# A change to a kernel

A Trainium2 kernel in raw Bass. Each change is traced through the code before it is run; then its result is given, and at the end why.

## The inputs

From the reference program:

~~~python
kernel_name = 'mk_vit_tower_d2_tok_img256_r4_3d72ec'
~~~

The reference program's inputs, by name, type and shape:

~~~text
x: float32 [64, 1, 64, 64]
L0_tok_W: float32 [64, 64]
L0_tok_b: float32 [64]
L0_attn_w_qkv: float32 [64, 192]
L0_attn_b_qkv: float32 [192]
L0_attn_w_proj: float32 [64, 64]
L0_attn_b_proj: float32 [64]
L0_attn_rel_pos_bias: float32 [8, 127]
L0_ffn_W_gat: float32 [64, 16]
L0_ffn_att_src: float32 [4, 4]
L0_ffn_att_dst: float32 [4, 4]
L0_ffn_b_gat: float32 [16]
L0_ffn_ln_gamma: float32 [16]
L0_ffn_ln_beta: float32 [16]
L0_ffn_W1: float32 [4, 64, 128]
L0_ffn_b1: float32 [4, 128]
L0_ffn_W2: float32 [4, 128, 64]
L0_ffn_b2: float32 [4, 64]
L0_ffn_edge_index: int32 [2, 262144]
L1_attn_Wq: float32 [64, 64]
L1_attn_bq: float32 [64]
L1_attn_Wk: float32 [64, 64]
L1_attn_bk: float32 [64]
L1_attn_Wv: float32 [64, 64]
L1_attn_bv: float32 [64]
L1_attn_Wl: float32 [64, 64]
L1_attn_bl: float32 [64]
L1_attn_gamma: float32 [64]
L1_attn_beta: float32 [64]
L1_ffn_gamma: float32 [64]
L1_ffn_beta: float32 [64]
L1_ffn_Wr: float32 [64, 8]
L1_ffn_br: float32 [8]
L1_ffn_W1: float32 [8, 64, 128]
L1_ffn_b1: float32 [8, 128]
L1_ffn_W2: float32 [8, 128, 64]
L1_ffn_b2: float32 [8, 64]
~~~

## The kernel

This version passes the check below. Parts that the changes do not touch are left out, as marked.

~~~python
import math
from contextlib import ExitStack
import concourse.bass as bass
from concourse import mybir
F32 = mybir.dt.float32
BF16 = mybir.dt.bfloat16
F16 = mybir.dt.float16
I32 = mybir.dt.int32
ALU = mybir.AluOpType
ACT = mybir.ActivationFunctionType
AX = mybir.AxisListType
P = 128
# ... lines 13 to 23 left out
EC = EDGES // P
EPS = 1e-5
GCH = 8
CCH = 24
REAL_TAKES = ((0, 256, 16), (256, 256, 4), (512, 512, 3), (1024, 1024, 2))
REAL_POOL = 8 * sum(n for _, _, n in REAL_TAKES)
RC = 160
LAST_TAKES = ((0, 512, 11), (512, 1024, 7))
LC = 672
XC = EC + 8
GX = 2
REST = EC + 1536 + REAL_POOL + RC
PER = RC // TILES
ROOM = PER * P
FOUND_CHUNKS = RC // GCH
RCH = 2 * PER
RCHUNKS = RC // RCH
PREFIX_STEP, MOVE_STEP, MOVES, RING = 9, 15, 2, 6
TURN_STEP = MOVE_STEP + FOUND_CHUNKS // MOVES + 1
def reach(j):
    share = 16384 / P / TILES
    first, last = GCH * j, GCH * j + GCH
    low = (last + 4.3 * math.sqrt(last)) / share
    high = (first - 4.3 * math.sqrt(first + 1)) / share
    return max(0, math.floor(TILES - low)), min(TILES - 1, math.floor(TILES - max(0, high))) + 1
def columns(t):
    chunks = [j for j in range(FOUND_CHUNKS) if reach(j)[0] <= t < reach(j)[1]]
    return GCH * chunks[0], GCH * chunks[-1] + GCH
REACH = max(b - a for a, b in map(reach, range(FOUND_CHUNKS)))
# ... lines 53 to 56 left out
NV = GH * (GE + 1)
def twice(eng, n, body):
    body(0, 0, True)
    body(1, 1, True)
    with eng.Fori(1, n // 2) as i:
# ... lines 62 to 68 left out
def equal(eng, out, index, values):
    pairs, n = out.shape[1], out.shape[2]
    return eng.tensor_tensor(out, bc_at(index[:, 0:n], 1, pairs),
                             bc_at(values.rearrange("p (c x) -> p c x", x=2), 2, n), ALU.is_equal)
def weighted_by(eng, out, onehot, values):
    return eng.tensor_tensor(out, onehot, bc_at(values.rearrange("p (c x) -> p c x", x=2), 2, out.shape[2]), ALU.mult)
# ... lines 75 to 83 left out
class Stage:
# ... lines 85 to 94 left out
    def __exit__(self, *exc):
        self.ctx.close()
        numbers = sorted(s.num for s in self.signals)
        while numbers:
            n = 1
            while n < len(numbers) and numbers[n] == numbers[0] + n:
# ... lines 101 to 107 left out
def allocate_constants(mem, a, k):
# ... lines 109 to 137 left out
    def row(v):
# ... lines 139 to 141 left out
    loads = [
        (k.wqkv[0:D, :], a["L0_attn_w_qkv"]), (k.wqkv[D:D + 1, :], row(a["L0_attn_b_qkv"])),
        (k.wproj[0:D, :], a["L0_attn_w_proj"]), (k.wproj[D:D + 1, :], row(a["L0_attn_b_proj"])),
# ... lines 145 to 151 left out
    for x in range(2):
        half = slice(x * D, (x + 1) * D)
# ... lines 154 to 171 left out
    for n, (w, b) in enumerate((("Wq", "bq"), ("Wk", "bk"), ("Wv", "bv"), ("Wl", "bl"))):
        loads += [(k.wl1[0:D, n, :], a[f"L1_attn_{w}"]), (k.wl1[D:D + 1, n, :], row(a[f"L1_attn_{b}"]))]
    return loads
def tokenize(nc, mem, a, k, h, xT_all, edges, lists, loads):
# ... lines 176 to 193 left out
    cut, turned, copied, mapped, saved = (
        mem.sem(f"patch_{x}") for x in ("cut", "turned", "copied", "mapped", "saved"))
    with nc.Block() as block:
# ... lines 197 to 212 left out
        def _(pool):
# ... lines 214 to 229 left out
            pool.iota(k.iota_lo[:], [[1, P]], base=0, channel_multiplier=0,
# ... lines 231 to 246 left out
        def _(pe):
# ... lines 248 to 250 left out
            for c in range(n):
# ... lines 252 to 257 left out
                ins.then_inc(turned, 1)
# ... lines 259 to 272 left out
        def _(act):
            for c in range(n):
                act.wait_ge(turned, c + 1)
# ... lines 276 to 282 left out
        def _(dve):
            def take(c):
                dve.wait_ge(loaded[c], 16)
                if c > 1:
                    dve.wait_ge(turned, c - 1)
# ... lines 288 to 313 left out
def normalize(nc, mem, k, h, xn, xT, call, projections, weight=None, out=None, affine=None,
              beside=None, halves=None, offset=None):
    s, xc, sq, xs, pT, pj = k.ln_s, xn, k.big, k.ln_xs, k.ln_pT, k.ln_pj
    step, centered, squared, summed, rooted, inverted, scaled, turned, evacuated, mapped, saved = k.ln_sems
# ... lines 318 to 320 left out
    with nc.Block() as block:
        @block.vector
        def _(dve):
            def center(g):
                part = slice(8 * g, 8 * g + 8)
                dve.tensor_reduce(s[:, 0, part], h[:, part, :], AX.X, ALU.add).then_inc(step, 1)
                dve.wait_ge(step, steps + 2 * g + 1)
                dve.tensor_scalar(s[:, 1, part], s[:, 0, part], 1.0 / D, None, ALU.mult).then_inc(step, 1)
                dve.wait_ge(step, steps + 2 * g + 2)
                dve.tensor_tensor(xc[:, part, :], h[:, part, :], bc(s[:, 1, part], D), ALU.subtract)\
                    .then_inc(centered, 1)
            def square_sum(g):
                part = slice(8 * g, 8 * g + 8)
                dve.wait_ge(squared, groups + g + 1)
                dve.tensor_reduce(s[:, 2, part], sq[:, part, :], AX.X, ALU.add).then_inc(summed, 1)
            def invert(g):
                part = slice(8 * g, 8 * g + 8)
                dve.wait_ge(rooted, groups + g + 1)
                dve.reciprocal(s[:, 4, part], s[:, 3, part]).then_inc(inverted, 1)
# ... lines 340 to 360 left out
        def _(pool):
            for c in range(n):
                pool.wait_ge(inverted, groups + c // 2 + 1)
                if c > 1:
                    pool.wait_ge(turned, chunks + c - 1)
                part = slice(4 * c, 4 * c + 4)
                pool.tensor_tensor(xs[c % 2][:], xc[:, part, :], bc(s[:, 4, part], D), ALU.mult)\
                    .then_inc(scaled, 1)
        @block.scalar
        def _(act):
            def evacuate(c):
                act.wait_ge(turned, chunks + c + 1)
# ... lines 373 to 378 left out
            for g in range(G + 3):
                if g < G:
                    part = slice(8 * g, 8 * g + 8)
                    act.wait_ge(centered, groups + g + 1)
                    act.activation(sq[:, part, :], xc[:, part, :], ACT.Square).then_inc(squared, 1)
                if 0 < g <= G:
                    part = slice(8 * g - 8, 8 * g)
                    act.wait_ge(summed, groups + g)
                    act.activation(s[:, 3, part], s[:, 2, part], ACT.Sqrt, bias=k.eps[:, 0:1], scale=1.0 / D)\
# ... lines 388 to 392 left out
        def _(pe):
            def project(c):
# ... lines 395 to 397 left out
                for t in range(4):
                    if halves is None:
                        tile = slice((4 * c + t) * P, (4 * c + t + 1) * P)
                        ins = pe.matmul(pj[c % 2][:, t, 0:N], xT[:, tile], weight)
                    else:
                        half, x = slice(t % 2 * D, (t % 2 + 1) * D), t // 2
# ... lines 404 to 406 left out
            for c in range(n):
# ... lines 408 to 414 left out
                ins.then_inc(turned, 1)
                if N and c > 0:
                    project(c - 1)
            if N:
                project(n - 1)
def window_attention(nc, mem, k, xT, h, edges, lists):
    qk = [mem.sb(f"wa_qk{b}", [P, 2, WIN]) for b in range(2)]
    kbd = [mem.sb(f"wa_kbd{b}", [P, NH, WIN]) for b in range(2)]
    vbd = [mem.sb(f"wa_vbd{b}", [P, 2, NH // 2, 2, HD + 1]) for b in range(2)]
    sc = [mem.sb(f"wa_scores{b}", [P, NH, WIN]) for b in range(2)]
    pr = [mem.sb(f"wa_probs{b}", [P, NH, WIN]) for b in range(2)]
    prT = [mem.sb(f"wa_probsT{b}", [P, NH // 2, P]) for b in range(2)]
    mx = [mem.sb(f"wa_max{b}", [P, NH]) for b in range(2)]
    rs = [mem.sb(f"wa_rsum{b}", [P, NH]) for b in range(2)]
    o = [mem.sb(f"wa_o{b}", [P, D]) for b in range(2)]
    oT = [mem.sb(f"wa_oT{b}", [D + 1, P]) for b in range(2)]
    qkv_ps = [mem.ps("wa_qkv_ps", [P, 512])] * 2
    edges.stage(mem)
    s_ps = [mem.ps(f"wa_s_ps{b}", [P, NH, WIN]) for b in range(2)]
    t_ps = [mem.ps(f"wa_t_ps{b}", [P, NH // 2, P]) for b in range(2)]
    o_ps = [mem.ps(f"wa_o_ps{b}", [P, 512]) for b in range(2)]
    names = ("qkv_done", "qk_ready", "kbd_ready", "v0_ready", "vbd_ready", "scores_done", "biased",
             "max_done", "shifted", "exp_done", "rsum_done", "probs_turned", "probsT_ready",
             "o_done", "o_scaled", "o_turned", "oT_ready", "proj_done", "added", "zeroed", "ones")
    (qkv_done, qk_ready, kbd_ready, v0_ready, vbd_ready, scores_done, biased, max_done, shifted,
     exp_done, rsum_done, probs_turned, probsT_ready, o_done, o_scaled, o_turned, oT_ready,
     proj_done, added, zeroed, ones) = (mem.sem("wa_" + x) for x in names)
    n = TILES
    OW = 2 * (HD + 1)
    with nc.Block() as block:
        @block.sync
        def _(sp):
            edges.store_lo(sp)
        @block.gpsimd
        def _(pool):
            def keys(c, b, first):
                pool.wait_ge(qk_ready, c + 1)
                if not first:
                    pool.wait_ge(scores_done, c - 1)
                pool.tensor_tensor(kbd[b][:], bc_at(qk[b][:, 1, :], 1, NH),
                                   bc(k.headmask[:, 0, :], WIN), ALU.mult).then_inc(kbd_ready, 1)
            def shift(c, b):
                pool.wait_ge(max_done, c + 1)
                pool.tensor_tensor(sc[b][:], sc[b][:], bc(mx[b][:], WIN), ALU.subtract).then_inc(shifted, 1)
            for b in range(2):
# ... lines 460 to 472 stand in the diff
                if c:
                    pe.wait_ge(qk_ready, c)
                    pe.wait_ge(vbd_ready, c)
                pe.sem_inc(k.pe_passed, 1)
                for r in range(2):
                    half = xT[:, c * P + r * WIN:c * P + (r + 1) * WIN]
                    for j in range(2):
                        pe.matmul(qkv_ps[b][r * D:(r + 1) * D, j * WIN:(j + 1) * WIN],
                                  k.wqkv[:, j * D:(j + 1) * D], half)
                for r in range(2):
                    window = xT[:, c * P + r * WIN:c * P + (r + 1) * WIN]
                    for t in range(2):
                        out = qkv_ps[b][t * WIN:(t + 1) * WIN, 2 * D + r * (D // 2):2 * D + (r + 1) * (D // 2)]
                        ins = pe.matmul(out.rearrange("s (g d) -> s g d", d=HD), window,
                                        k.wqkv[:, 2 * D:3 * D].rearrange("k (g t d) -> k t g d", t=2, d=HD)[:, t])
                ins.then_inc(qkv_done, 1)
            def scores(c, b, first):
                pe.wait_ge(qk_ready, c + 1)
                pe.wait_ge(kbd_ready, c + 1)
                if not first:
                    pe.wait_ge(biased, c - 1)
                pe.sem_inc(k.pe_passed, 1)
                for r in range(2):
                    half = slice(r * D, (r + 1) * D)
                    ins = pe.matmul(s_ps[b][half], qk[b][half, 0, :], kbd[b][half])
                ins.then_inc(scores_done, 1)
            def turn(c, b, first):
                pe.wait_ge(exp_done, c + 1)
                if not first:
                    pe.wait_ge(probsT_ready, c - 1)
                for g in range(NH // 2):
                    ins = pe.transpose(t_ps[b][:, g, :], pr[b][:, 2 * g:2 * g + 2, :], k.ident[:])
                ins.then_inc(probs_turned, 1)
            def values(c, b, first):
                pe.wait_ge(probsT_ready, c + 1)
                pe.wait_ge(vbd_ready, c + 1)
                if not first:
                    pe.wait_ge(added, c - 1)
                for r in range(2):
                    for g in range(NH // 2):
                        ins = pe.matmul(o_ps[b][r * WIN:(r + 1) * WIN, OW * g:OW * (g + 1)],
                                        prT[b][:, g, r * WIN:(r + 1) * WIN], vbd[b][:, r, g])
                ins.then_inc(o_done, 1)
            def turn_out(c, b):
                pe.wait_ge(o_scaled, c + 1)
                pe.sem_inc(k.pe_passed, 1)
# ... lines 519 to 548 left out
        def _(act):
# ... lines 550 to 556 left out
            def values(c, b, first):
# ... lines 558 to 560 left out
                for t in range(2):
                    half = slice(t * WIN, (t + 1) * WIN)
# ... lines 563 to 569 left out
            def turned(c, b, first):
# ... lines 571 to 577 left out
            def step(c, b, first=False, start=False, end=False, last=False):
                turned(c, b, first)
# ... lines 580 to 593 left out
            with act.Fori(1, n // 2 - 1) as i:
# ... lines 595 to 600 left out
        def _(dve):
# ... lines 602 to 624 left out
                                  o_ps[b][:, 256:256 + D], ALU.add).then_inc(added, 1)
            for b in range(2):
                dve.memset(vbd[b][:], 0.0).then_inc(zeroed, 1)
            dve.wait_ge(zeroed, 2)
            for b in range(2):
                for x in range(2):
                    dve.memset(vbd[b][x * WIN:(x + 1) * WIN, :, :, x, HD:HD + 1], 1.0).then_inc(ones, 1)
                dve.memset(oT[b][D:D + 1, :], 1.0).then_inc(ones, 1)
            for b in range(2):
                bias(b, b, True)
            for c in range(n):
                b = c % 2
                edges.now = c
                for _ in range(3):
                    next(lists, None)
                scale(c, b, c < 2)
                if c > 0:
                    add(c - 1, 1 - b)
                if c + 2 < n:
                    bias(c + 2, b, False)
            add(n - 1, 1)
class EdgeLists:
    def __init__(self, mem, nc):
        self.scratch = mem.sb("edge_scratch", [P, 3 * EC + REST])
        self.src, self.dst = (self.scratch[:, x * EC:x * EC + EC].bitcast(I32) for x in range(2))
        self.keys, self.other = mem.sb("edge_keys", [P, EC]), mem.sb("edge_other", [P, EC])
        self.lasts = self.scratch[:, 2 * EC:3 * EC]
        self.rest = self.scratch[:, 3 * EC:3 * EC + REST]
        self.more, self.eight = mem.sb("edge_more", [P, XC]), mem.sb("edge_eight", [P, 8])
        self.last_found = mem.sb("last_found", [P, LC])
        self.digits = [self.scratch[:, x * LC:x * LC + LC].bitcast(I32) for x in range(2)]
        self.last_lo, self.last_hi = mem.sb("last_dst_lo", [P, LC], BF16), mem.sb("last_dst_hi", [P, LC], BF16)
        self.counts, self.before = mem.sb("found_counts", [P, TILES]), mem.sb("found_before", [P, TILES])
        self.low, self.high = mem.sb("reach_low", [P, RC]), mem.sb("reach_high", [P, RC])
        self.lower, self.iota16 = mem.sb("lower_partitions", [P, P]), mem.sb("iota_fp16", [P, P], F16)
        self.iota_rep = mem.sb("iota_fp16_twice", [P, P, 2], F16)
        self.iota_p = mem.sb("iota_partition", [P, 1])
        self.src_index = mem.sb("slot_src_index", [P, RC], I32)
        self.slot_lo, self.slot_lo16 = mem.sb("slot_dst_lo", [P, RC]), mem.sb("slot_dst_lo16", [P, RC], F16)
        self.loT = mem.sb("slot_dst_lo_T", [P, 2, P], BF16)
        self.found = mem.sb("edge_found", [P, RC])
        self.onehot = mem.sb("slot_onehot", [P, RCHUNKS, PER, P, 2], BF16)
        self.lo_dram = nc.dram_tensor("slot_lo_dram", (RC, P), BF16, kind="Internal").ap()
        self.stat, self.top = mem.sb("edge_stat", [P, 2]), mem.sb("edge_top", [P, 2])
# ... lines 669 to 678 stand in the diff
    def load(self, sp, edges):
        edges = edges.rearrange("a (p c) -> a p c", p=P)
        sp.dma_start(self.src, edges[0]).then_inc(self.loaded, 16)
        sp.dma_start(self.dst, edges[1]).then_inc(self.loaded, 16)
    def stage(self, mem):
        self.bank = mem.ps("edge_bank", [P, 512])
        room = self.scratch[:, 2 * LC:2 * LC + 10 * RC]
        self.ints = [room[:, x * RC:(x + 1) * RC].bitcast(I32) for x in range(3)]
        self.floats = [room[:, x * RC:(x + 1) * RC] for x in range(3, 8)]
        self.slot = [room[:, x * RC:(x + 1) * RC].bitcast(I32) for x in range(8, 10)]
        room = self.onehot[:].rearrange("p c i q j -> p (c i q j)")
        self.match = room[:, 0:TILES * SPAN].rearrange("p (t c) -> p t c", t=TILES)
        row, col = GCH * P, GCH * 2 * REACH * PER
        self.to_row = [room[:, b * row:(b + 1) * row].bitcast(F16).rearrange("p (c q x) -> p c q x", c=GCH // 2, x=2)
                       for b in range(RING)]
        room = room[:, RING * row:]
# ... lines 695 to 702 stand in the diff
            low, high = reach(j)
            part = slice(GCH * j, GCH * j + GCH)
            pool.memset(self.low[:, part], float(low)).then_inc(self.filled, 1)
            pool.memset(self.high[:, part], float(high)).then_inc(self.filled, 1)
        pool.iota(self.iota16[:], [[1, P]], base=0, channel_multiplier=0,
                  allow_small_or_imprecise_dtypes=True).then_inc(self.filled, 1)
        pool.iota(self.iota_p[:], [[1, 1]], base=0, channel_multiplier=1,
                  allow_small_or_imprecise_dtypes=True).then_inc(self.filled, 1)
        pool.memset(self.lower[:], 1.0).then_inc(self.filled, 1)
        pool.wait_ge(self.filled, 2 * FOUND_CHUNKS + 3)
        pool.affine_select(self.lower[:], self.lower[:], [[1, P]], ALU.is_gt, 0.0, base=0,
                           channel_multiplier=-1).then_inc(self.filled, 1)
        pool.tensor_copy(self.iota_rep[:], bc(self.iota16[:], 2)).then_inc(self.filled, 1)
    def after(self, dve, ins):
        ins.then_inc(self.step, 1)
        self.done += 1
        dve.wait_ge(self.step, self.done)
    def halve(self, dve, source, low, high):
        n = source.shape[1] // 2
        dve.tensor_tensor(low, source[:, 0:n], source[:, n:2 * n], ALU.min).then_inc(self.step, 1)
        self.done += 1
        self.after(dve, dve.tensor_tensor(high, source[:, 0:n], source[:, n:2 * n], ALU.max))
    def largest(self, dve, out, source):
        self.after(dve, dve.max(out, source))
        self.after(dve, dve.match_replace(source, out, source, 0.0))
    def form(self, dve, k):
        A, B, L = self.keys[:], self.other[:], self.lasts
        rest = self.rest
        dve.wait_ge(self.loaded, 32)
        self.after(dve, dve.tensor_scalar(A, self.src, float(M - 1), 1.0, ALU.min, ALU.add))
        self.after(dve, dve.scalar_tensor_tensor(B, self.dst, float(M), A, ALU.mult, ALU.add))
        yield
        self.after(dve, dve.scalar_tensor_tensor(B, self.dst, float(M), B, ALU.is_lt, ALU.mult))
        yield
        self.after(dve, dve.scalar_tensor_tensor(L, A, float(M), B, ALU.is_equal, ALU.mult))
        yield
        self.after(dve, dve.tensor_tensor(A, B, L, ALU.subtract))
        yield
        half, quarter = self.scratch[:, 0:EC // 2], self.scratch[:, EC // 2:EC // 4 * 3]
        self.halve(dve, A, rest[:, 1024:2048], half)
        yield
        self.halve(dve, half, rest[:, 512:1024], quarter)
        self.halve(dve, quarter, rest[:, 256:512], rest[:, 0:256])
# ... lines 746 to 752 left out
        at = 0
        for start, width, passes in REAL_TAKES:
            for i in range(passes):
                self.largest(dve, pool[:, at:at + 8], rest[:, start:start + width])
                at += 8
# ... lines 758 to 765 left out
        dve.wait_ge(self.filled, 2 * FOUND_CHUNKS + 5)
# ... lines 767 to 777 left out
        for t in range(TILES):
            x, y = columns(t)
            dve.tensor_scalar(self.match[:, t, 0:y - x], bucket[:, x:y], float(t + 1), 0.0, ALU.is_equal, ALU.add,
                              accum_out=self.counts[:, t:t + 1]).then_inc(self.bucketed, 1)
            if t % 8 == 7:
                yield
        assert self.now < PREFIX_STEP, self.now
        takes = [(start, width) for start, width, passes in LAST_TAKES for _ in range(passes)]
        took = 0
        def take_last():
            nonlocal took
            if took < len(takes):
                start, width = takes[took]
                x = 512 + 8 * took
                self.largest(dve, self.last_found[:, x:x + 8], rest[:, EC + start:EC + start + width])
                took += 1
        while self.now < PREFIX_STEP + 2:
            take_last()
            yield
        dve.wait_ge(self.prefixed, 1)
        self.after(dve, dve.tensor_copy(self.before[:], self.bank[:, 2 * RC:2 * RC + TILES]))
        for t in range(TILES):
            x, y = columns(t)
            self.after(dve, dve.scalar_tensor_tensor(index[:, x:y], self.match[:, t, 0:y - x],
                                                     self.before[:, t:t + 1], index[:, x:y], ALU.mult, ALU.add))
            if t % 8 == 7:
                yield
        self.after(dve, dve.scalar_tensor_tensor(inside, index, float(ROOM), inside, ALU.is_lt, ALU.mult))
        self.after(dve, dve.tensor_tensor(weight, self.found[:], inside, ALU.mult))
        self.after(dve, dve.tensor_tensor(rest[:, REST - RC:REST], self.found[:], weight, ALU.subtract))
        self.after(dve, dve.tensor_copy(node, index))
        self.after(dve, dve.tensor_scalar(src, node, 7, None, ALU.arith_shift_right))
        self.after(dve, dve.tensor_scalar(node, node, P - 1, None, ALU.bitwise_and))
        yield
        self.after(dve, dve.tensor_tensor(hi, hi, self.low[:], ALU.subtract))
        row16, col16, high16, low16 = self.move16
        self.after(dve, dve.scalar_tensor_tensor(col16, hi, float(PER), src, ALU.mult, ALU.add))
        self.after(dve, dve.scalar_tensor_tensor(index, node, 1.0, inside, ALU.add, ALU.mult))
        self.after(dve, dve.tensor_scalar(row16, index, -1.0, None, ALU.add))
        self.after(dve, dve.tensor_scalar(src, key, 511, None, ALU.bitwise_and))
        self.after(dve, dve.tensor_copy(low16, src))
        self.after(dve, dve.tensor_scalar(src, key, 9, 1023, ALU.arith_shift_right, ALU.bitwise_and))
        self.after(dve, dve.tensor_scalar(high16, src, 1.0, None, ALU.add))
        yield
# ... lines 822 to 839 stand in the diff
            yield
        slots = self.bank[:, 0:2 * RC].rearrange("p (x c) -> p x c", x=2)
        entry, digit = self.slot
        dve.wait_ge(self.moved, FOUND_CHUNKS)
        self.after(dve, dve.tensor_scalar(entry, slots[:, 0], -1.0, None, ALU.add))
        self.after(dve, dve.tensor_scalar(digit, entry, 7, None, ALU.bitwise_and))
        self.after(dve, dve.scalar_tensor_tensor(self.src_index[:], digit, 512.0, slots[:, 1], ALU.mult, ALU.add))
        self.after(dve, dve.tensor_scalar(weight, slots[:, 0], 0.0, 512.0, ALU.is_equal, ALU.mult))
        self.after(dve, dve.tensor_tensor(self.src_index[:], self.src_index[:], weight, ALU.add))
        self.after(dve, dve.tensor_scalar(digit, entry, 3, None, ALU.arith_shift_right))
        dve.tensor_copy(self.slot_lo[:], digit).then_inc(self.decoded, 1)
        dve.tensor_copy(self.slot_lo16[:], digit).then_inc(self.decoded, 1)
        dve.wait_ge(self.decoded, 2)
        yield
        while self.now < TURN_STEP + 4:
            take_last()
            yield
        turned = self.bank[:, 0:2 * P].rearrange("p (x q) -> p x q", x=2)
        dve.wait_ge(self.turned, 1)
        dve.tensor_copy(self.loT[:, 0, :], turned[:, 0]).then_inc(self.turned_out, 1)
        dve.tensor_copy(self.loT[0:RC - P, 1, :], turned[0:RC - P, 1]).then_inc(self.turned_out, 1)
        yield
        for c in range(RCHUNKS):
            part = self.slot_lo16[:, RCH * c:RCH * c + RCH]
            equal(dve, self.onehot[:, c], self.iota_rep[:], part).then_inc(self.onehot_ready, 1)
            if c % 2 == 1:
                yield
        while took < len(takes):
            take_last()
            yield
        self.after(dve, dve.memset(self.last_found[:, 512 + 8 * took:LC], 0.0))
        self.after(dve, dve.tensor_scalar(self.more[:, 0:EC], rest[:, 0:EC], 0.0, 0.0, ALU.is_gt, ALU.add,
                                          accum_out=self.stat[:, 0:1]))
        yield
        self.after(dve, dve.tensor_scalar(self.more[:, 0:REST - EC], rest[:, EC:REST], 0.0, 0.0, ALU.is_gt, ALU.add,
                                          accum_out=self.stat[:, 1:2]))
        dve.tensor_tensor(self.stat[:, 0:1], self.stat[:, 0:1], self.stat[:, 1:2], ALU.add).then_inc(self.counted, 1)
        yield
        node, digit = self.digits
        self.after(dve, dve.tensor_scalar(node, self.last_found[:], 1.0 / M, -1.0, ALU.mult, ALU.add))
        self.after(dve, dve.tensor_scalar(digit, node, 7, None, ALU.arith_shift_right))
        self.after(dve, dve.tensor_copy(self.last_hi[:], digit))
        yield
# ... lines 883 to 888 stand in the diff
            pe.wait_ge(self.bucketed, TILES)
            pe.matmul(self.bank[:, 2 * RC:2 * RC + TILES], self.lower[:], self.counts[:]).then_inc(self.prefixed, 1)
        if c == MOVE_STEP:
            pe.wait_ge(self.move_ready, 1)
            pe.matmul(self.bank[:, 0:2 * RC], k.zero_mm[:, 0:P], k.zero_mm[:, 0:2 * RC], start=True, stop=False,
                      skip_group_check=True)
# ... lines 895 to 901 stand in the diff
                                    stop=j == FOUND_CHUNKS - 1, skip_group_check=True)
                ins.then_inc(self.moved, 1)
        if c == TURN_STEP + 2:
            pe.wait_ge(self.decoded, 2)
            pe.transpose(self.bank[:, 0:P], self.slot_lo[:, 0:P], k.ident[:])
            pe.transpose(self.bank[0:RC - P, P:2 * P], self.slot_lo[:, P:RC], k.ident[:]).then_inc(self.turned, 1)
    def store_lo(self, sp):
        sp.wait_ge(self.turned_out, 2)
        sp.dma_start(self.lo_dram[0:P, :], self.loT[:, 0, :]).then_inc(self.lo_stored, 16)
        sp.dma_start(self.lo_dram[P:RC, :], self.loT[0:RC - P, 1, :]).then_inc(self.lo_stored, 16)
    def reduce_counts(self, pool):
        pool.wait_ge(self.counted, 1)
        pool.partition_all_reduce(self.top[:, 0:1], self.stat[:, 0:1], P, bass.bass_isa.ReduceOp.max)\
            .then_inc(self.reduced, 1)
    def find_more(self, dve):
        lim, limits = self.lim, self.limits
        dve.wait_ge(self.reduced, 1)
        self.after(dve, dve.tensor_scalar(lim[:, 0:1], self.top[:, 0:1], 7.0, None, ALU.add))
        self.after(dve, dve.tensor_scalar(lim[:, 1:2], self.top[:, 0:1], float(GX - 1), None, ALU.add))
        self.after(dve, dve.tensor_scalar(lim[:, 0:1], lim[:, 0:1], 3, None, ALU.arith_shift_right))
        sh = GX.bit_length() - 1
        self.after(dve, dve.tensor_scalar(lim[:, 1:2], lim[:, 1:2], sh, None, ALU.arith_shift_right))
        self.after(dve, dve.tensor_scalar(limits[:], lim[:], 1.0, None, ALU.max))
        trips = dve.value_load(self.limits[0:1, 0:1], min_val=1, max_val=XC // 8)
        rest = self.rest
        with dve.Fori(0, trips) as i:
            eight = self.eight[:]
            dve.max(eight, rest).then_inc(self.found_more, 1)
            dve.wait_ge(self.found_more, 3 * i + 1)
            dve.sem_inc(self.passed, 1)
            dve.match_replace(rest, eight, rest, 0.0).then_inc(self.found_more, 1)
            dve.tensor_copy(self.more[:, bass.ts(i, 8)], eight).then_inc(self.found_more, 1)
            dve.wait_ge(self.found_more, 3 * i + 3)
def graph_router(nc, mem, a, k, hg, edges, lists, xT, ys, gates):
    W = GH * GE
    srow, drow = mem.sb("src_rows", [P, TILES, NSRC]), mem.sb("dst_rows", [P, TILES, NDST])
    srow_dram = nc.dram_tensor("src_rows_dram", (M + 1, NSRC), F32, kind="Internal").ap()
    drow_dram = nc.dram_tensor("dst_rows_dram", (M, NDST), F32, kind="Internal").ap()
    last, counts = mem.sb("last_row", [P, NSRC]), mem.sb("last_counts", [P, TILES])
    nobody = mem.sb("nobody_row", [1, NSRC])
    table = mem.sb("dst_table", [P, TILES, 3, NDST], BF16)
    e = mem.sb("router_e", [P, 3, TILES, GH])
    mx, top = mem.sb("src_max", [P, GH]), mem.sb("src_top", [P, GH])
    own = mem.sb("own_values", [P, TILES, GH, GE + 1])
# ... lines 946 to 964 left out
    room = edges.rest[:, GX * TILES * NV:]
    hs = [room[:, b * 512:(b + 1) * 512] for b in range(2)]
    room, n = room[:, 1024:], RCH * NV
    val = [room[:, b * n:(b + 1) * n].rearrange("p (c h e) -> p c h e", c=RCH, h=GH) for b in range(2)]
    left = room[:, 2 * n:3 * n].rearrange("p (c v) -> p c v", c=RCH)
    room = room[:, 3 * n:].bitcast(BF16)
    parts = [room[:, b * 3 * n:(b + 1) * 3 * n].rearrange("p (c s v) -> p c s v", c=RCH, s=3) for b in range(2)]
    room = edges.scratch[:, 0:3 * EC].bitcast(BF16)
    wide, narrow = P * CCH, TILES * CCH
    clo = [room[:, b * wide:(b + 1) * wide].rearrange("p (c q x) -> p c q x", c=CCH // 2, x=2) for b in range(2)]
    room = room[:, 3 * wide:]
    chi = [room[:, b * narrow:(b + 1) * narrow].rearrange("p (c q x) -> p c q x", c=CCH // 2, x=2) for b in range(2)]
    iota_twice = room[:, 2 * narrow:2 * narrow + 2 * P].rearrange("p (q x) -> p q x", x=2)
# ... lines 978 to 984 left out
    room = room[:, 3 * narrow:].bitcast(F32)
    xolo = room[:, 0:GX * P].rearrange("p (c q) -> p c q", c=GX)
    xohi = room[:, GX * P:GX * (P + TILES)].rearrange("p (c q) -> p c q", c=GX)
# ... lines 988 to 1011 left out
    with nc.Block() as block:
        @block.vector
        def _(dve):
            done = 0
            def after(ins):
                nonlocal done
                ins.then_inc(step, 1)
                done += 1
                dve.wait_ge(step, done)
# ... lines 1021 to 1056 left out
            def count(c):
# ... lines 1058 to 1060 left out
                part = slice(CCH * c, CCH * c + CCH)
                equal(dve, clo[q], iota_twice, edges.last_lo[:, part]).then_inc(clo_ready, 1)
                equal(dve, chi[q], iota_twice, edges.last_hi[:, part]).then_inc(chi_ready, 1)
# ... lines 1064 to 1067 left out
            def more(i):
                def follow(ins, at):
                    ins.then_inc(more_step, 1)
                    dve.wait_ge(more_step, 10 * i + at)
# ... lines 1072 to 1085 left out
                dve.sem_inc(more_shifted, 1)
# ... lines 1087 to 1139 left out
            for c in range(RCHUNKS):
# ... lines 1141 to 1152 left out
                if c == MIDDLE:
                    with dve.Fori(0, trips) as i:
# ... lines 1155 to 1158 left out
        def _(pool):
# ... lines 1160 to 1173 left out
            for c in range(1, RCHUNKS):
                gather(c)
                if c == MIDDLE:
# ... lines 1177 to 1179 left out
                    with pool.Fori(0, trips) as i:
                        pool.wait_ge(more_keyed, 2 * i + 2)
                        pool.sem_inc(k.pool_passed, 1)
# ... lines 1183 to 1190 left out
        def _(sp):
# ... lines 1192 to 1203 left out
            sp.wait_ge(edges.lo_stored, 32)
# ... lines 1205 to 1212 left out
        def _(act):
# ... lines 1214 to 1222 left out
            for c in range(RCHUNKS):
# ... lines 1224 to 1227 left out
                if c == MIDDLE:
                    act.wait_ge(edges.found_more, 3)
                    trips = act.value_load(edges.limits[0:1, 1:2], min_val=1, max_val=XC // GX)
                    with act.Fori(0, trips) as i:
# ... lines 1232 to 1234 left out
        def _(pe):
            def fetch(c):
# ... lines 1237 to 1240 left out
                for j in range(RCH):
                    x = RCH * c + j
                    ins = pe.matmul(dst_ps[b][:, j].rearrange("p s f -> p (s f)"), lo_row[c % 2][:, j * P:(j + 1) * P],
                                    table[:, 2 * c + j // PER].rearrange("p s f -> p (s f)"))
                ins.then_inc(dst_done, 1)
            def sums(c):
                b = c % 2
                pe.wait_ge(parts_ready, c + 1)
                for j in range(RCH):
                    ins = pe.matmul(sum_ps[b][:, j // PER].rearrange("p s v -> p (s v)"),
                                    edges.onehot[:, c, j // 2, :, j % 2], parts[b][:, j].rearrange("p s v -> p (s v)"),
                                    start=j % PER == 0, stop=j % PER == PER - 1)
# ... lines 1253 to 1274 left out
            for part in (acc[:, 0, 0:HALF], acc[:, 1, 0:HALF], count_acc, count_sum):
                pe.matmul(part, k.zero_mm[:, 0:P], k.zero_mm[:, 0:part.shape[1]], start=True, stop=False,
# ... lines 1277 to 1280 left out
            for c in range(RCHUNKS):
# ... lines 1282 to 1291 left out
                if c == MIDDLE:
                    pe.wait_ge(edges.found_more, 3)
                    trips = pe.value_load(edges.limits[0:1, 1:2], min_val=1, max_val=XC // GX)
                    with pe.Fori(0, trips) as i:
# ... lines 1296 to 1306 left out
            for part in (acc[:, 0, 0:HALF], acc[:, 1, 0:HALF], count_acc, count_sum):
                ins = pe.matmul(part, k.zero_mm[:, 0:P], k.zero_mm[:, 0:part.shape[1]], start=False, stop=True,
# ... lines 1309 to 1311 left out
    room = edges.onehot[:].rearrange("p c i q j -> p (c i q j)").bitcast(F32)
    agg, nrm, sq = (room[:, x * TILES * W:(x + 1) * TILES * W].rearrange("p (t f) -> p t f", f=W) for x in range(3))
# ... lines 1314 to 1319 left out
    with nc.Block() as block:
        @block.vector
        def _(dve):
            done = 0
            def after(ins):
                nonlocal done
                ins.then_inc(fstep, 1)
                done += 1
                dve.wait_ge(fstep, done)
# ... lines 1329 to 1334 left out
            for half in range(2):
                part = own[:, half * 16:(half + 1) * 16].rearrange("p t h e -> p (t h e)")
                after(dve.tensor_tensor(part, part, acc[:, half, 0:HALF], ALU.add))
# ... lines 1338 to 1361 left out
    with nc.Block() as block:
        @block.vector
        def _(dve):
            top.shift(dve)
            for _ in top.choose(dve, slice(0, TILES)):
# ... lines 1367 to 1370 left out
class TopTwo:
# ... lines 1372 to 1379 left out
    def after(self, dve, ins):
        ins.then_inc(self.step, 1)
        self.done += 1
        dve.wait_ge(self.step, self.done)
    def shift(self, dve):
        self.after(dve, dve.tensor_reduce(self.s[:, 0], self.scores[:], AX.X, ALU.max))
        dve.tensor_tensor(self.z[:], self.scores[:], bc(self.s[:, 0], self.E), ALU.subtract).then_inc(self.shifted, 1)
# ... lines 1387 to 1409 left out
def combine(nc, mem, k, ys, gates, h):
# ... lines 1411 to 1419 left out
    split, zeroed, turned, copied, spread, gated, folded, added = (
        mem.sem("combine_" + x) for x in ("split", "zeroed", "turned", "copied", "spread", "gated", "folded", "added"))
    with nc.Block() as block:
# ... lines 1423 to 1455 left out
        def _(act):
            for c in range(n):
                act.wait_ge(turned, c + 1)
# ... lines 1459 to 1462 left out
        def _(pe):
            def turn(c):
                if c > 1:
                    pe.wait_ge(copied, c - 1)
                pe.transpose(g_ps[c % 2][:], parts[:, 4 * c:4 * c + 4].rearrange("p t j e -> p (t j e)"), k.ident[:])\
                  .then_inc(turned, 1)
# ... lines 1469 to 1496 left out
def experts(nc, mem, k, x2, logits, gates, h, out):
# ... lines 1498 to 1501 left out
    part = [mem.sb(f"gate_part{j}", [P, TILES, E], BF16) for j in range(3)]
# ... lines 1503 to 1519 left out
    with nc.Block() as block:
        @block.tensor
        def _(pe):
            def hidden(u):
# ... lines 1524 to 1526 left out
                for a in range(2):
                    half = slice(a * D, (a + 1) * D)
# ... lines 1529 to 1583 left out
        def _(act):
# ... lines 1585 to 1590 left out
            def turned(i):
# ... lines 1592 to 1606 left out
            for u in range(UNITS):
# ... lines 1608 to 1610 left out
                if u == 0:
                    turned(0)
                elif e == E - 2 and i + 1 < UNITS // E:
                    turned(i + 1)
                gate(u)
        @block.vector
        def _(dve):
            def weigh(u):
                e = u % E
                dve.wait_ge(y_done, u + 1)
                dve.wait_ge(G_ready, u + 1)
                if u > 1:
                    dve.wait_ge(added, u - 1)
                dve.scalar_tensor_tensor(tmp[u % 2][:], y_ps[u % 2][:], k.b2_cols[:, e:e + 1], G[u % 2][:], ALU.add,
                                         ALU.mult).then_inc(weighted, 1)
# ... lines 1626 to 1629 left out
            def form_gates(i):
                tiles = slice(8 * i, 8 * i + 8)
                yield from top.choose(dve, tiles)
                source = gates[:, tiles]
                for j in range(3):
                    dve.tensor_copy(part[j][:, tiles], source).then_inc(split, 1)
                    dve.wait_ge(split, 8 * i + 3 * j + 1)
                    dve.tensor_copy(parts[:, tiles, j, :], part[j][:, tiles]).then_inc(split, 1)
                    if j < 2:
                        dve.tensor_tensor(rest[:, tiles], source, part[j][:, tiles], ALU.subtract).then_inc(split, 1)
# ... lines 1640 to 1643 left out
            top.shift(dve)
            for _ in form_gates(0):
                pass
            for u in range(UNITS):
                i, e = divmod(u, E)
                weigh(u)
# ... lines 1650 to 1676 left out
        def _(sp):
            tokens = out.rearrange("(t r) s d -> (r s) t d", r=2)
            for i in range(4):
                sp.wait_ge(summed, 2 * i + 2)
                tiles = slice(i * TILES // 4, (i + 1) * TILES // 4)
                sp.dma_start(tokens[:, tiles, :], h[:, tiles, :]).then_inc(stored, 16)
            sp.wait_ge(stored, 64)
def image_attention(nc, mem, k, xT, yT, stats):
# ... lines 1685 to 1697 left out
    names = ("x_ready", "qk_done", "v_done", "qk_ready", "v_ready", "scores_done", "max_done", "shifted", "exp_done",
             "sum_done", "rsum_done", "probs_done", "turned", "probsT_ready", "o_done", "oT_ready", "y_done",
             "y_saved", "counted", "ones", "xs_zeroed", "oT_zeroed")
    (x_ready, qk_done, v_done, qk_ready, v_ready, scores_done, max_done, shifted, exp_done, sum_done, rsum_done,
     probs_done, turned, probsT_ready, o_done, oT_ready, y_done, y_saved, counted, ones, xs_zeroed, oT_zeroed) = (
         mem.sem("ia_" + x) for x in names)
    n = 8
    def steps(eng, step):
        step(0, 0, True)
        step(1, 1, True)
        with eng.Fori(1, n // 2 - 1) as i:
# ... lines 1709 to 1714 left out
    with nc.Block() as block:
        @block.gpsimd
        def _(pool):
# ... lines 1718 to 1722 left out
            def normal(c, b, first):
                pool.wait_ge(rsum_done, c + 1)
                if not first:
                    pool.wait_ge(turned, c - 1)
# ... lines 1727 to 1740 left out
        def _(pe):
            def queries(c, b, first):
# ... lines 1743 to 1745 left out
                pe.sem_inc(k.pe_passed, 1)
# ... lines 1747 to 1751 left out
            def values_in(c, b, first):
                if not first:
                    pe.wait_ge(y_saved, c - 1)
                    pe.sem_inc(k.pe_passed, 1)
# ... lines 1756 to 1758 left out
            def scores(c, b, first):
# ... lines 1760 to 1762 left out
                pe.sem_inc(k.pe_passed, 1)
                for p in range(2):
                    for r in range(2):
                        half = slice(r * D, (r + 1) * D)
                        pe.matmul(s_ps[b][half, p, :], qk[b][half, 0, p, :], qk[b][half, 1, p, :])
            def more_scores(b):
                for p in range(2, 4):
                    for r in range(2):
                        half = slice(r * D, (r + 1) * D)
                        ins = pe.matmul(s_ps[b][half, p, :], qk[b][half, 0, p, :], qk[b][half, 1, p, :])
                ins.then_inc(scores_done, 1)
            def turn(c, b, first):
# ... lines 1775 to 1777 left out
                pe.sem_inc(k.pe_passed, 1)
                for p in range(4):
                    ins = pe.transpose(t_ps[b][:, p, :], pr[b][:, p, :], k.ident[:])
                ins.then_inc(turned, 1)
            def values_out(c, b):
                pe.wait_ge(probsT_ready, c + 1)
                pe.wait_ge(v_ready, c + 1)
                pe.sem_inc(k.pe_passed, 1)
# ... lines 1786 to 1789 left out
            def project(c, b):
                pe.wait_ge(oT_ready, c + 1)
                pe.sem_inc(k.pe_passed, 1)
# ... lines 1793 to 1813 left out
        def _(act):
# ... lines 1815 to 1830 left out
            def turn(c, b, first):
                act.wait_ge(turned, c + 1)
# ... lines 1833 to 1855 left out
        def _(dve):
# ... lines 1857 to 1861 left out
            def shift(c, b, first):
                dve.wait_ge(scores_done, c + 1)
                dve.tensor_reduce(mx[b][:], s_ps[b][:], AX.X, ALU.max).then_inc(max_done, 1)
                dve.wait_ge(max_done, c + 1)
                if not first:
                    dve.wait_ge(exp_done, c - 1)
                dve.tensor_tensor(sc[b][:], s_ps[b][:], bc(mx[b][:], WIN), ALU.subtract).then_inc(shifted, 1)
# ... lines 1869 to 1878 left out
            def step(c, b, first):
                if has(c, 1):
                    shift(c + 1, 1 - b, isinstance(c, int) and c == 0)
# ... lines 1882 to 1885 left out
            shift(0, 0, True)
            sums(0, 0, True)
            steps(dve, step)
def batch_norm_add(nc, mem, k, xT, yT, stats, h):
# ... lines 1890 to 1894 left out
    step, var_ready, std_ready, scaled, relued, summed, turned, added = (
        mem.sem("bn_" + x) for x in ("step", "var_ready", "std_ready", "scaled", "relued", "summed", "turned", "added"))
    n = 8
    with nc.Block() as block:
        @block.vector
        def _(dve):
# ... lines 1901 to 1911 left out
            def total(c, b, first):
                dve.wait_ge(relued, c + 1)
                if not first:
                    dve.wait_ge(turned, c - 1)
                dve.tensor_tensor(s[b][:], r[b][:], xT[0:D, bass.ts(c, 512)], ALU.add).then_inc(summed, 1)
            def add(c, b):
                dve.wait_ge(turned, c + 1)
# ... lines 1919 to 1926 left out
            with dve.Fori(1, n // 2 - 1) as i:
# ... lines 1928 to 1947 left out
        def _(pe):
            def turn(c, b, first):
# ... lines 1950 to 1952 left out
                pe.sem_inc(k.pe_passed, 1)
                for t in range(4):
                    ins = pe.transpose(t_ps[b][:, t, :], s[b][:, t * P:(t + 1) * P], k.ident[0:D, 0:D])
                ins.then_inc(turned, 1)
# ... lines 1957 to 1959 left out
def program(nc, a, out):
    Stage.cooling = []
    with ExitStack() as ctx:
# ... lines 1963 to 1977 left out
        k.ln_sems = [mem.sem(f"ln_{x}") for x in (
            "step", "centered", "squared", "summed", "rooted", "inverted", "scaled", "turned", "evacuated",
# ... lines 1980 to 1993 left out
        with stage() as em:
            edges = EdgeLists(em, nc)
            ys = [[t[:].rearrange("p t d -> p (t d)") for t in (xn, k.big)], [edges.keys[:], edges.other[:]]]
# ... lines 1997 to 2038 left out
~~~

## The check

Each version is built for the chip and then run in the instruction-level simulator with its race detector on. The run must end, and the outputs must be finite and agree with the reference within bounds. A version can fail by a data race, a semaphore race, a deadlock, NaN or inf, wrong values, a read of memory that it has not written, or a refusal by the build. The simulator fills memory that was never written with NaN and refuses most reads of bytes that still belong to an earlier tile.

## Change 1, to the kernel above

~~~diff
--- before.py
+++ after.py
@@ -460,13 +460,10 @@
                 keys(b, b, True)
             for b in range(2):
                 shift(b, b)
-            with pool.Fori(0, n // 2 - 2) as i:
-                for b in range(2):
-                    keys(2 * i + b + 2, b, False)
-                    shift(2 * i + b + 2, b)
-            for b in range(2):
-                keys(n - 2 + b, b, False)
-                shift(n - 2 + b, b)
+            for c in range(2, n):
+                keys(c, c % 2, False)
+                shift(c, c % 2)
+                edges.weigh(pool, c)
         @block.tensor
         def _(pe):
             def qkv(c, b, first):
@@ -669,10 +666,10 @@
         self.lim = mem.sb("edge_limits", [P, 2], I32)
         self.limits = mem.sb("edge_trips", [P, 2], I32)
         (self.loaded, self.step, self.reduced, self.counted, self.found_more, self.passed, self.filled,
-         self.bucketed, self.prefixed, self.move_ready, self.moved, self.decoded, self.turned, self.turned_out,
+         self.bucketed, self.prefixed, self.at_ready, self.weighed, self.move_ready, self.moved, self.decoded, self.turned, self.turned_out,
          self.lo_stored, self.onehot_ready) = (mem.sem("edges_" + x) for x in (
              "loaded", "step", "rest_reduced", "rest_counted", "more_found", "vector_waits_passed", "reach_filled",
-             "bucketed", "prefixed", "move_ready", "moved", "decoded", "lo_turned", "lo_turned_out", "lo_stored",
+             "bucketed", "prefixed", "at_ready", "weighed", "move_ready", "moved", "decoded", "lo_turned", "lo_turned_out", "lo_stored",
              "onehot_ready"))
         self.done = 0
         self.now = -1
@@ -695,8 +692,9 @@
         self.to_col = [room[:, b * col:(b + 1) * col].bitcast(F16)\
                        .rearrange("p (y c q x) -> p y c q x", y=2, c=GCH // 2, x=2) for b in range(RING)]
         room = room[:, RING * col:]
-        self.at_col = room[:, 0:col // 2].bitcast(F16).rearrange("p (c q x) -> p c q x", c=GCH // 2, x=2)
-        room = room[:, col // 2:]
+        self.at_col = [room[:, b * col // 2:(b + 1) * col // 2].bitcast(F16)\
+                       .rearrange("p (c q x) -> p c q x", c=GCH // 2, x=2) for b in range(2)]
+        room = room[:, col:]
         self.move16 = [room[:, x * RC:(x + 1) * RC].bitcast(F16) for x in range(4)]
     def constants(self, pool):
         for j in range(FOUND_CHUNKS):
@@ -822,18 +820,16 @@
         for j in range(FOUND_CHUNKS):
             assert self.now < MOVE_STEP + j // MOVES, (j, self.now)
             wide = PER * (reach(j)[1] - reach(j)[0])
-            while self.now <= MOVE_STEP + (j - RING) // MOVES:
+            while self.now <= MOVE_STEP + (j - RING) // MOVES or self.now < MOVE_STEP - 2 + j // MOVES:
                 take_last()
                 yield
             if j >= RING:
                 dve.wait_ge(self.moved, j - RING + 1)
             part, iota = slice(GCH * j, GCH * j + GCH), self.iota_rep[:]
-            row, col, at = self.to_row[j % RING], self.to_col[j % RING], self.at_col[:, :, 0:wide]
-            equal(dve, row, iota, row16[:, part]).then_inc(self.move_ready, 1)
-            self.after(dve, equal(dve, at, iota, col16[:, part]))
-            weighted_by(dve, col[:, 0, :, 0:wide], at, high16[:, part]).then_inc(self.move_ready, 1)
-            self.after(dve, weighted_by(dve, col[:, 1, :, 0:wide], at, low16[:, part]))
-            dve.sem_inc(self.move_ready, 1)
+            equal(dve, self.to_row[j % RING], iota, row16[:, part]).then_inc(self.move_ready, 1)
+            if j > 1:
+                dve.wait_ge(self.weighed, 2 * j - 2)
+            equal(dve, self.at_col[j % 2][:, :, 0:wide], iota, col16[:, part]).then_inc(self.at_ready, 1)
             yield
         while self.now < TURN_STEP:
             take_last()
@@ -883,6 +879,16 @@
         self.after(dve, dve.tensor_scalar(digit, node, P - 1, None, ALU.bitwise_and))
         self.after(dve, dve.tensor_copy(self.last_lo[:], digit))
         yield
+    def weigh(self, pool, c):
+        if MOVE_STEP <= c < MOVE_STEP + FOUND_CHUNKS // MOVES:
+            for j in range(MOVES * (c - MOVE_STEP), MOVES * (c - MOVE_STEP + 1)):
+                part, wide = slice(GCH * j, GCH * j + GCH), PER * (reach(j)[1] - reach(j)[0])
+                pool.wait_ge(self.at_ready, j + 1)
+                if j >= RING:
+                    pool.wait_ge(self.moved, j - RING + 1)
+                col, at = self.to_col[j % RING], self.at_col[j % 2][:, :, 0:wide]
+                weighted_by(pool, col[:, 0, :, 0:wide], at, self.move16[2][:, part]).then_inc(self.weighed, 1)
+                weighted_by(pool, col[:, 1, :, 0:wide], at, self.move16[3][:, part]).then_inc(self.weighed, 1)
     def multiply(self, pe, c, k):
         slots = self.bank[:, 0:2 * RC].rearrange("p (x c) -> p x c", x=2)
         if c == PREFIX_STEP:
@@ -895,7 +901,8 @@
         if MOVE_STEP <= c < MOVE_STEP + FOUND_CHUNKS // MOVES:
             for j in range(MOVES * (c - MOVE_STEP), MOVES * (c - MOVE_STEP + 1)):
                 low, high = reach(j)
-                pe.wait_ge(self.move_ready, 3 * (j + 1))
+                pe.wait_ge(self.move_ready, j + 1)
+                pe.wait_ge(self.weighed, 2 * j + 2)
                 for i in range(GCH):
                     ins = pe.matmul(slots[:, :, PER * low:PER * high], self.to_row[j % RING][:, i // 2, :, i % 2],
                                     self.to_col[j % RING][:, :, i // 2, 0:PER * (high - low), i % 2], start=False,
~~~

### Trace

1. Hunks in order.
 - Window attention, GpSimd: the `Fori` over `keys`/`shift` becomes a Python loop for c = 2..31, with `edges.weigh(pool, c)` after each `shift`.
 - `EdgeLists.__init__`: adds semaphores `at_ready` and `weighed`, with two matching names in the same positions.
 - `stage`: `at_col` becomes two buffers, and `move16` moves up by `col // 2`.
 - `form`: the wait loop gains a condition. VectorE now forms only `to_row` and `at_col`, and `move_ready` counts one per chunk.
 - New `weigh`: GpSimd writes both halves of `to_col`.
 - `multiply`: TensorE waits for `move_ready >= j+1` and `weighed >= 2j+2`.

2. Constants. `share` is 16384/128/TILES. RC = 160, and the `own[:, half * 16:...]` halves give TILES = 32. Hence PER = 5, FOUND_CHUNKS = 20, RCHUNKS = 16. Move steps are 15..24 and TURN_STEP = 26. The old pool code covered 0, 1, then 2..29 in the loop, then 30, 31. The new code covers 0, 1, 2..31, each once and in the same order.

3. Does the larger `at_col` overrun its room? `onehot` has 16·5·128·2 = 20480 two-byte elements. `row` = 1024, so six take 6144. For REACH, chunk 9 has low = (80+38.5)/4 = 29.6 and high = (72−36.7)/4 = 8.8, giving range 2..24, width 22. Chunk 10 gives 0..22, also 22; chunk 8 gives 21. So `col` = 8·2·22·5 = 1760, and six take 10560, reaching 16704. The two `at_col` slots are 16704..17584 and 17584..18464; each 880 = 4·110·2 fits the rearrange. `move16` ends at 18464+640 = 19104, below 20480.

4. Does the moved `move16` meet `match`? `match` occupies 32·SPAN from 0. SPAN's line is left out, but `columns(7)` covers chunks 7..19, 104 columns, so about 3328 elements. It would need SPAN above 577 to reach 18464, and there are only 160 columns. No overlap.

5. When does VectorE form each chunk? The old condition holds while now <= 15+(j−6)//2 = 12+j//2. The added one holds while now < 13+j//2. These are identical for every j, also below RING because the division floors. From now = 11, the 32 `before` steps yield four times (three at 11, one at 12), then two more yields finish 12. Chunks 0 and 1 are formed at 13 with a hold on the third `next`, chunks 2 and 3 at 14, chunks 18 and 19 at 22. The assert now < 15+j//2 holds throughout.

6. First trip, j = 0. VectorE writes `to_row[0]` (`move_ready` 1) and `at_col[0]` (`at_ready` 1). GpSimd at c = 15 does `pool.wait_ge(self.at_ready, j + 1)` and reads `at_col[0]`, `move16[2]` and `move16[3]`. Those are `high16` and `low16` by the unpacking `row16, col16, high16, low16 = self.move16`. Each was written through `self.after`, so VectorE had waited on their completion before the instruction that increments `at_ready`. The new cross-engine read is covered. GpSimd's write to `to_col[0]` starts at element 6144, above the old `match` bytes; their last readers were also in `self.after`, before `at_ready`.

7. Reuse of `at_col`. At j = 2 VectorE waits `weighed >= 2`, both products of chunk 0. At j = 7 it waits 12 = chunks 0..5, and slot 1 was last read by chunk 5. At j = 19 it waits 36 = chunks 0..17. Correct each time. Can a later product's increment stand in for an earlier one? All come from GpSimd. The Trainium skill gives its queue as strict FIFO (ScalarE/VectorE/GpSimdE queues) but warns that one core may start the next instruction before another finishes. An instruction signals only when all eight cores are done, and each core takes the products in order, so a later product finishing implies the earlier one finished. Both products also read only partitions their own core handles.

8. Reuse of `to_row` and `to_col`. VectorE keeps `wait_ge(self.moved, j - RING + 1)` before `to_row`; GpSimd has the same before `to_col`. At j = 6 that is `moved >= 1`, chunk 0's matmuls, which read slot 0. At j = 19 it is 14, chunk 13, slot 1. TensorE's `weighed >= 2j+2` is 2 for j = 0 and 40 for j = 19, exactly the products through j. The initial zeroing matmul waits `move_ready >= 1`; that increment follows the awaited copy of `bank[:, 2*RC:...]` to `before`, so the bank is free.

9. Are products legal on GpSimd? `weighted_by(pool, ...)` is a `tensor_tensor` mult with fp16 SBUF operands shaped [P, 4, wide, 2]. The engine reaches no PSUM here, and the shapes are those VectorE used. The product is not an accumulation: one at most per element, an indicator times a value, so rounding is unchanged.

10. Could the three engines wait in a circle? VectorE at now = c forms chunks 2(c−13) and the next, waiting for products made in GpSimd step c+1. That step needs `shift(c+1)`, hence `max_done` c+2 from `bias(c+1)`, which VectorE issued at step c−1. It needs `keys(c+1)`, which must already have run for `scores(c+1)` to feed that bias. Its own `at_ready` needs VectorE step c−1, also past, and its `moved` needs TensorE step c−2. For c = 14: chunk 2 waits for chunk 0 in pool step 15, whose `bias(15)` came at VectorE step 13. It closes. The last, c = 22, needs pool step 23 and `bias(23)` from VectorE step 21.

11. The opposite direction: `scores(c+1)` on TensorE needs `keys(c+1)`, now queued behind `weigh(c)`. That needs `at_ready` from VectorE step c−2 and `moved` from TensorE step c−3. VectorE reaches `bias(c+1)` only at step c−1, after that forming. At c = 18, chunks 6 and 7 were formed at now = 16 and `moved` 2 comes from TensorE step 15. No loop. `multiply(c)` needs `weigh(c)`, hence `scores(c)` issued earlier on TensorE; its place in TensorE's loop is left out.

12. Leaving the phase. Before `onehot` is overwritten, VectorE waits `moved >= 20`. That follows TensorE's `weighed >= 40`, which follows GpSimd's last reads of `at_col` and `move16` and its last writes of `to_col`. The chain is complete. `step` is counted inside `after`, so the removed uses leave no mismatch. No printed line still uses a `3 * (j + 1)` count. Two extra semaphores are small against the 256 on the core, of which some are reserved; the total cannot be formed.

13. Weighing: buffers, counts and reuse all close. The riskiest new access is VectorE's rewrite of `at_col[j % 2]`, closed by `dve.wait_ge(self.weighed, 2 * j - 2)`. The residual doubt is where TensorE calls `multiply`. The forecast is that the version passes.

Verdict before the run: it passes the check (chance of passing: 87 in 100).

### Result

The version passed the check. It also gave the right result on a Trainium2 chip.

## Why change 1 passed

A near version deadlocked:

~~~text
DeadlockException: Deadlock detected!
simulate(): machine quiescent with 16 timeline(s) still parked — deadlock:
  core 0 I-1458: parked on SemWait { wait: SyncWait { sync_type: semaphore, id: 168, ant_name: Some("wa_o_scaled"), wait_mode: sem_ge_imm, wait_value: Some(15), wait_reg: None }, receive_overhead_ns: 12 }
  core 0 I-2353: parked on SemWait { wait: SyncWait { sync_type: semaphore, id: 169, ant_name: Some("wa_o_turned"), wait_mode: sem_ge_reg, wait_value: None, wait_reg: Some("Activation_tmp_2322") }, receive_overhead_ns: 8 }
[cut]
~~~

From that version to this one:

~~~diff
--- before.py
+++ after.py
@@ -464,5 +464,5 @@
                 keys(c, c % 2, False)
                 shift(c, c % 2)
-                edges.weigh(pool, c - 1)
+                edges.weigh(pool, c)
         @block.tensor
         def _(pe):
@@ -821,5 +821,5 @@
             assert self.now < MOVE_STEP + j // MOVES, (j, self.now)
             wide = PER * (reach(j)[1] - reach(j)[0])
-            while self.now <= MOVE_STEP + (j - RING) // MOVES:
+            while self.now <= MOVE_STEP + (j - RING) // MOVES or self.now < MOVE_STEP - 2 + j // MOVES:
                 take_last()
                 yield
~~~

The easiest place to break was the loop of waits between VectorE and GpSimd. At `edges.now` 14 VectorE forms chunk 2 and issues `dve.wait_ge(self.weighed, 2 * j - 2)`, which is 2: both products of chunk 0. Those come from `weigh` with step 15.

With `edges.weigh(pool, c)` they stand behind `shift(15, 1)`, which needs `bias(15)`. VectorE issued that at step 13, so the wait can be met.

In the near version `edges.weigh(pool, c - 1)` puts them behind `shift(16, 0)`. That needs `max_done` 17 from `bias(16)`, which VectorE issues at step 14 only after the three `next(lists, None)` calls. VectorE waits for GpSimd and GpSimd for VectorE.

The message fits: `wa_o_scaled` never reaches 15, because `scale(14)` also follows the blocked `next`. The parked wait is likely `turn_out(14)` on TensorE, and the Activation wait on `wa_o_turned` hangs from it. The pair itself is not in the cut message.

The second differing line does nothing: `(j - RING) // MOVES` is `j // MOVES - 3`, so both conditions hold up to 12 + j//2. The argument `c` alone removes the cycle. The rule, that each engine meets its waits in its own issue order, follows from the code and the message.

The trace in hindsight. The forecast was right. Step 10 decided it: it paired chunk 2's wait with pool step 15 and `bias(15)` from VectorE step 13, the exact link the near version breaks. Step 5 rightly found the two loop conditions identical. Step 11 left open the place of `multiply` in TensorE's loop, which stands in left-out lines; the completed run settles that it closes no cycle. Step 4 bounded SPAN without its line, by the 160 columns. Step 12 could form no semaphore total; the build accepted it. The chip run gave the right result, and separately from the simulator supports the GpSimd reasoning of step 7 for that run.

To carry over. When work moves to another engine's queue inside a software pipeline, find for each reuse wait the step that issues the awaited work, then check that neither it nor anything ahead of it on that queue depends, directly or through other engines, on instructions the waiting engine issues after the wait.
